# A change to a kernel

A Trainium2 kernel in raw Bass. Each change is traced through the code before it is run; then its result is given, and at the end why.

## The inputs

From the reference program:

~~~python
kernel_name = 'mk_decoder_preln_d1_seqx_r4_8e77e9'
~~~

The reference program's inputs, by name, type and shape:

~~~text
x: float32 [32, 128, 512]
ctx_1024: float32 [32, 128, 256]
fside_BxSx2_0: float32 [32, 128, 2]
L0_attn_Wq: float32 [512, 512]
L0_attn_Wk: float32 [512, 512]
L0_attn_Wv: float32 [512, 512]
L0_attn_Wo: float32 [512, 512]
L0_xattn_Wq: float32 [512, 512]
L0_xattn_Wkv: float32 [256, 1024]
L0_xattn_Wout: float32 [512, 512]
L0_xattn_bout: float32 [512]
L0_ffn_wq_gate: int32 [1408, 512]
L0_ffn_s_gate: float32 [1408]
L0_ffn_wq_up: int32 [1408, 512]
L0_ffn_s_up: float32 [1408]
L0_ffn_wq_down: int32 [512, 1408]
L0_ffn_s_down: float32 [512]
~~~

## The kernel

This version passes the check below. Parts that the changes do not touch are left out, as marked.

~~~python
import math
from contextlib import ExitStack, contextmanager
import numpy as np
import concourse.bass as bass
from concourse import mybir
P = 128
B = 32
D = 512
KT = D // P
CD = 256
CKT = CD // P
H1, DK1 = 16, 32
H2, DK2 = 32, 16
HID = 1408
HT = HID // P
G = 4
TPB = 4
NBLK = B // TPB
EPS = 1e-5
ZERO_POINT = 128.0
# ... lines 21 to 42 left out
def build_decoder(nc, x, ctx_in, pos, consts, wq1, wk1, wv1, wo1, wq2, wkv2, wo2, bout,
# ... lines 44 to 47 left out
    AX = mybir.AxisListType.X
    es = ExitStack()
    with es:
# ... lines 51 to 54 left out
        ffn = ffn_head_layout(shared_f, shared, i32, wg, wu, wd)
        ffn["low_flag"] = low_flag
        ffn["x2_out"] = es.enter_context(nc.semaphore("x2_stored"))
# ... lines 58 to 61 left out
PIECES = [(kind, j, min(2, HT - j)) for j in range(0, HT, 2) for kind in "gud"]
HEAD = 3
# ... lines 64 to 67 left out
def piece_source(n, wg, wu, wd):
    kind, j, m = PIECES[n]
# ... lines 70 to 72 left out
def piece_view(n, flat):
    kind, j, m = PIECES[n]
    return flat.rearrange("p (k n) -> p k n", k=m if kind == "d" else KT)
def two_types(nc, es, name, shape, fp32, fp32r):
    with ExitStack() as first:
        loaded = first.enter_context(nc.sbuf_tensor(f"{name}_loaded", shape, fp32))
    return loaded, es.enter_context(nc.sbuf_tensor(name, shape, fp32r))
# ... lines 80 to 93 left out
def attention_phase(nc, fp32, fp32r, ALU, ACT, AX, x, ctx_in, pos, consts,
                    wq1, wk1, wv1, wo1, wq2, wkv2, wo2, bout, x2_dram, shared_f, shared, ident, mhalf_c, ffn):
    es = ExitStack()
    with es:
        def sb(name, shape, dt=fp32):
            return es.enter_context(nc.sbuf_tensor(name, shape, dt))
        def sem(name):
            return es.enter_context(nc.semaphore(name))
        WSRC = [("q1", wq1, KT, D), ("k1", wk1, KT, D), ("v1", wv1, KT, D), ("kv2", wkv2, CKT, 2 * D),
                ("o1", wo1, KT, D), ("q2", wq2, KT, D), ("o2", wo2, KT, D)]
        WHI = {n: shared[:, 2 * i, :].rearrange("p (k m) -> p k m", k=KT) for i, (n, _, _, _) in enumerate(WSRC[:3])}
        WLO = {n: shared[:, 2 * i + 1, :].rearrange("p (k m) -> p k m", k=KT) for i, (n, _, _, _) in enumerate(WSRC[:3])}
# ... lines 106 to 129 left out
        v2e, v2o = sb("v2e", [P, H2 // 2, 2, DK2]), sb("v2o", [P, H2 // 2, 2, DK2])
        prob = sb("prob", [P, G, G, P])
        probT = sb("probT", [P, G, G, P])
        nmax = sb("nmax", [P, G, G])
# ... lines 134 to 136 left out
        rT1, rT2 = sb("rT1", [P, D]), sb("rT2", [P, D])
        cn, cn_h, cn_l = sb("cn", [P, KT, P]), sb("cn_h", [P, KT, P], fp32r), sb("cn_l", [P, KT, P], fp32r)
# ... lines 139 to 147 left out
        fve, fr0, fnt = sb("fve", [P, TPB]), sb("fr0", [P, TPB]), sb("fnt", [P, 4, TPB])
# ... lines 149 to 152 left out
        bank = [es.enter_context(nc.psum_tensor(f"bank{n}", [P, 512], fp32)) for n in range(8)]
        S = bank[0:G]
        PA, PB, PC, TC = bank[4:8]
        FZ = S
# ... lines 157 to 162 left out
        mv_r = {n: sem(f"mean_var{n}_ready") for n in (1, 2)}
        ve_r = {n: sem(f"var_eps{n}_ready") for n in (1, 2)}
        rs_r = {n: sem(f"rough_rstd{n}_ready") for n in (1, 2)}
        z_r = {n: sem(f"z{n}_ready") for n in (1, 2)}
# ... lines 167 to 170 left out
        NAMES = ("q1", "k1", "q2", "k2")
        pj = {n: sem(f"proj_{n}_done") for n in NAMES + ("v1", "v2", "o1", "o2")}
        ab = {n: sem(f"rope_{n}_products") for n in NAMES}
        rot = {n: sem(f"rope_{n}_ready") for n in NAMES}
        rT_d = {n: sem(f"{n}_transposed") for n in NAMES}
        rT_r = {n: sem(f"{n}T_ready") for n in NAMES}
        k2T_c = sem("k2T_copied")
        v1_r, v2_r = sem("v1_ready"), sem("v2_ready")
        s_done = {n: sem(f"scores{n}_done") for n in (1, 2)}
        nmax_r = {n: sem(f"nmax{n}_ready") for n in (1, 2)}
        p_r = {n: sem(f"prob{n}_ready") for n in (1, 2)}
        pT_d = {n: sem(f"prob{n}T_done") for n in (1, 2)}
# ... lines 183 to 205 stand in the diff
                eng.wait_ge(s, value)
        def is_first(q):
            return isinstance(q, int) and q == 0
        def kind(u):
            return int(u[0])
        def nth(u, q):
            return q if u == "1" else 2 * q + (u == "2b")
        def head(u, c, i):
            if u == "1":
                return G * i + c
            j, odd = 2 * (u == "2b") + i // 2, i % 2
            return 2 * (G * j + c) + odd
# ... lines 218 to 220 left out
        L, M, N = B - 1, B - 2, B - 3
# ... lines 222 to 231 left out
        def _(sp):
            sp.dma_start(xA[:, :], x[0, :, :]).then_inc(x_in, 16)
            for n, (name, src, k, m) in enumerate(WSRC):
# ... lines 235 to 239 left out
                sp.dma_start(whole(name), src.rearrange("(k p) n -> p k n", p=P)).then_inc(w_in[name], 16)
# ... lines 241 to 243 left out
            def turn(sq, cq, nx, nz, oq):
                if sq is not None and cq is not None and not isinstance(sq, int):
                    sp.wait_ge(rng_r, cq - 1)
                    for n in range(3):
                        sp.dma_start(window[:, n, :], ffn["rows"][n][:, bass.ds((cq - 2) * STEP, WINDOW)]).then_inc(rng_in, 16)
# ... lines 249 to 268 left out
            def load_ffn_head():
                sp.wait_ge(rng_p, 1)
                sp.dma_start(rng_line[:, :], rng_col[:, :]).then_inc(rng_row, 16)
                sp.wait_ge(pj["v1"], B)
                sp.wait_ge(x2_out, 16 * (B - 3))
                sp.dma_start(ffn["xn"], block_rows(x2_dram, 0)).then_inc(f_xn, 16)
                for n in range(HEAD):
                    sp.dma_start(ffn["raw"][n], ffn["source"][n]).then_inc(f_w[n], 16)
            schedule(turn, sp.Fori, last)
        @block.gpsimd
        def _(pool):
# ... lines 280 to 282 left out
            pool.memset(v2e[:, :, :, :], 0.0).then_inc(c_zero, 1)
            pool.memset(v2o[:, :, :, :], 0.0).then_inc(c_zero, 1)
            pool.memset(mhalf_c[:, :], -0.5).then_inc(c_zero, 1)
# ... lines 286 to 289 left out
            for r in range(G):
                rows = slice(32 * r, 32 * (r + 1))
                pool.wait_ge(c_ready, r + 1)
                pool.affine_select(out=causal[rows, :, :], in_=causal[rows, :, :], compare_op=ALU.is_ge, fill=NEG,
                                   base=0, pattern=[[32, G], [-1, P]], channel_multiplier=1).then_inc(c_ready, 1)
            pool.wait_ge(c_ready, G + 1)
            pool.affine_select(out=ident_b[:, :], in_=ident_b[:, :], compare_op=ALU.not_equal, fill=1.0,
                               base=0, pattern=[[-1, P]], channel_multiplier=1).then_inc(c_ready, 1)
            def rough_rstd(n, q):
                pool.wait_ge(ve_r[n], q + 1)
                pool.tensor_tensor(r0[n][:, :], ve[n][:, :], mhalf_c[:, 0:1], ALU.pow).then_inc(rs_r[n], 1)
# ... lines 301 to 303 left out
            def spread(n, q, r, tile, h, w):
                wait(pool, ri_d[n], q)
                pool.wait_ge(ri_r[n], q + 1)
                pool.tensor_tensor(tile[:, :, :], r[:, :].unsqueeze(2).to_broadcast([P, h, w]),
                                   one_c[:, :].unsqueeze(2).to_broadcast([P, h, w]), ALU.mult).then_inc(rb_r[n], 1)
            def split_ctx(q):
                pool.wait_ge(cx_in, 16 * (q + 1))
                wait(pool, pj["v2"], q)
                pool.tensor_tensor(cxT_h[:, :, :], cx[:, :, :], one_c[:, :].unsqueeze(2).to_broadcast([P, CKT, P]),
                                   ALU.mult).then_inc(cxT_hi, 1)
                pool.wait_ge(cxT_hi, q + 1)
                pool.tensor_tensor(cxT_l[:, :, :], cx[:, :, :], cxT_h[:, :, :], ALU.subtract).then_inc(cxT_lo, 1)
            def key_pairs(q):
                pool.wait_ge(k2T_c, q + 1)
                keys = RA["k2"][:, :].rearrange("p (k t) -> p k t", k=KT)
                for n in range(2):
                    mask = cst[:, 2 * DK1 + n:2 * DK1 + n + 1].unsqueeze(2).to_broadcast([P, KT, P])
                    last = pool.tensor_tensor(kT2[:, :, n, :], keys, mask, ALU.mult)
                last.then_inc(rT_r["k2"], 1)
            def add_bias(q):
                pool.wait_ge(x1_r, q + 1)
                wait(pool, x2_r, q)
                pool.tensor_tensor(x1B[:, :], x1A[:, :], bout_b[:, :], ALU.add).then_inc(x1b_r, 1)
            def last():
                ctx_low(2, N)
                rope_sum("q2", M)
                spread(1, L, rinv1, rbc1, H1, DK1)
                split_ctx(L)
                add_bias(M)
# ... lines 333 to 342 stand in the diff
                ctx_low(2, L)
            def ctx_low(n, q):
                pool.wait_ge(cn_r[n], q + 1)
                pool.tensor_tensor(cn_l[:, :, :], cn[:, :, :], cn_h[:, :, :], ALU.subtract).then_inc(cn_lo[n], 1)
            def turn(sq, cq, nx, nz, oq):
                if is_first(nx):
                    rope_sum("q1", nx)
                    rope_sum("k1", nx)
                if is_first(sq):
                    split_ctx(sq)
# ... lines 353 to 384 left out
        def _(pe):
# ... lines 386 to 389 left out
            def project(dst, th, tl, name, k, cols=slice(0, D), lo_ready=None, fresh=False):
                hi, lo = WHI[name], WLO[name]
# ... lines 392 to 404 left out
            def scores1():
# ... lines 406 to 415 left out
                last.then_inc(s_done[1], 1)
            def scores2(u, groups=range(G)):
                for i in range(2):
                    j = 2 * (u == "2b") + i
                    for g in groups:
                        rows = slice(2 * DK2 * g, 2 * DK2 * (g + 1))
                        last = nc.tensor.matmul(S[g][:, 2 * P * i:2 * P * (i + 1)], qT2[rows, j, :],
                                                kT2[rows, j, :, :].rearrange("p e t -> p (e t)"),
                                                start=True, stop=True, skip_group_check=True)
                last.then_inc(s_done[2], 1)
            def transpose_prob(u, q):
                k = kind(u)
                for swap in range(2):
                    for pair in range(2):
                        if swap == 0:
                            pe.wait_ge(p_r[k], G * nth(u, q) + 2 * pair + 2)
                        else:
                            pe.wait_ge(cross_d[k], 2 * nth(u, q) + pair + 1)
                        pe.sem_inc(gate, 1)
                        for i in range(G):
                            for half, rows in enumerate(HALVES):
                                c = 2 * pair + (half ^ swap)
                                last = nc.tensor.transpose(S[c][:, i * P + rows.start:i * P + rows.stop],
                                                           prob[rows, c, i, :], ident[rows, rows])
                        if swap == 0:
# ... lines 441 to 446 stand in the diff
            def attend1():
                for j in range(KT):
                    for c in range(G):
                        h = head("1", c, j)
                        last = nc.tensor.matmul(PC[DK1 * c:DK1 * (c + 1), j * P:(j + 1) * P], v1[:, DK1 * h:DK1 * (h + 1)],
                                                probT[:, c, j, :], start=True, stop=True, skip_group_check=True)
                last.then_inc(av_d[1], 1)
            def attend2(u, dst=PB):
                for i in range(2):
                    j = 2 * (u == "2b") + i
                    for odd, v in enumerate((v2e, v2o)):
                        for g in range(G):
                            last = nc.tensor.matmul(dst[2 * DK2 * g:2 * DK2 * (g + 1), j * P:(j + 1) * P],
                                                    v[:, G * j + g, :, :].rearrange("p a d -> p (a d)"), probT[:, g, 2 * i + odd, :],
                                                    start=(j == 0 and odd == 0), stop=(odd == 1), skip_group_check=True)
                last.then_inc(av_d[2], 1)
            def columns(t):
                return lambda j: t[:, j * P:(j + 1) * P]
            def transpose_z1(q, dst=PC):
# ... lines 466 to 474 left out
            def project_q1(nx):
                pe.wait_ge(zT_hi[1], nx + 1)
                project(PA, z1T_h, z1T_l, "q1", KT, lo_ready=(zT_lo[1], nx + 1)).then_inc(pj["q1"], 1)
# ... lines 478 to 480 left out
            def project_k1(q):
                pe.wait_ge(rT_r["q1"], q + 1)
                project(PA, z1T_h, z1T_l, "k1", KT).then_inc(pj["k1"], 1)
            def first_projections():
                pe.wait_ge(zT_hi[1], 1)
                project(PA, z1T_h, z1T_l, "q1", KT, lo_ready=(zT_lo[1], 1), fresh=True).then_inc(pj["q1"], 1)
                project(TC, z1T_h, z1T_l, "k1", KT, fresh=True).then_inc(pj["k1"], 1)
                pe.wait_ge(zT_lo[1], 1)
                project(PC, z1T_h, z1T_l, "v1", KT, fresh=True).then_inc(pj["v1"], 1)
# ... lines 490 to 492 left out
                transpose4(TC, columns(RA["k1"])).then_inc(rT_d["k1"], 1)
            def turn(sq, cq, nx, nz, oq):
# ... lines 495 to 505 left out
                if is_first(sq):
# ... lines 507 to 510 left out
                    project(PB, cxT_h, cxT_l, "kv2", CKT, slice(0, D), fresh=True).then_inc(pj["k2"], 1)
                if has_o:
# ... lines 513 to 517 left out
                    transpose4(TC, columns(rbc2[:, :, :].rearrange("p h d -> p (h d)"))).then_inc(ri_d[2], 1)
                if has_c:
# ... lines 520 to 523 left out
                    project(PA, z2T_h, z2T_l, "q2", KT, lo_ready=(zT_lo[2], cq + 1), fresh=is_first(cq)).then_inc(pj["q2"], 1)
                if has_o:
                    pe.wait_ge(cn_r[2], oq + 1)
                    project(PB, cn_h, cn_l, "o2", KT, lo_ready=(cn_lo[2], oq + 1), fresh=is_first(oq)).then_inc(pj["o2"], 1)
                if is_first(cq):
                    project(TC, cxT_h, cxT_l, "kv2", CKT, slice(D, 2 * D)).then_inc(pj["v2"], 1)
# ... lines 530 to 534 left out
                if has_c and not is_first(cq):
                    if has_o:
                        pe.wait_ge(riT_r[2], oq + 1)
                    project(TC, cxT_h, cxT_l, "kv2", CKT, slice(D, 2 * D)).then_inc(pj["v2"], 1)
# ... lines 539 to 550 left out
                if has_s:
                    pe.wait_ge(rb_r[1], sq + 1)
                    if has_c:
                        pe.wait_ge(v2_r, cq + 1)
                    transpose4(TC, columns(rbc1[:, :, :].rearrange("p h d -> p (h d)"))).then_inc(ri_d[1], 1)
# ... lines 556 to 560 left out
                if has_s:
                    pe.wait_ge(cn_r[1], sq + 1)
                    project(PC, cn_h, cn_l, "o1", KT, lo_ready=(cn_lo[1], sq + 1), fresh=is_first(sq)).then_inc(pj["o1"], 1)
# ... lines 564 to 567 left out
                if has_s and has_c:
                    pe.wait_ge(cxT_lo, sq + 1)
                    pe.wait_ge(riT_r[1], sq + 1)
                    project(TC, cxT_h, cxT_l, "kv2", CKT, slice(0, D)).then_inc(pj["k2"], 1)
# ... lines 572 to 576 left out
                if has_c:
                    if has_o:
                        pe.wait_ge(x2_r, oq + 1)
                    pe.wait_ge(v2_r, cq + 1)
# ... lines 581 to 585 left out
                if has_s:
                    pe.wait_ge(rot["k2"], sq + 1)
                    if is_first(sq):
                        pe.wait_ge(riT_r[1], 1)
                    transpose4(TC, columns(RA["k2"])).then_inc(rT_d["k2"], 1)
# ... lines 591 to 595 left out
                if has_n:
                    project_v1(range(V1_SPLIT, len(V1_STEPS))).then_inc(pj["v1"], 1)
                if has_s:
                    pe.wait_ge(z_r[2], sq + 1)
                    pe.wait_ge(k2T_c, sq + 1)
                    transpose4(TC, columns(z2)).then_inc(zT_d[2], 1)
# ... lines 602 to 604 left out
            def transpose_reciprocals(n, q):
                tile = (rbc1, rbc2)[n - 1]
                pe.wait_ge(rb_r[n], q + 1)
                transpose4(TC, columns(tile[:, :, :].rearrange("p h d -> p (h d)"))).then_inc(ri_d[n], 1)
            def project_q2(q):
                pe.wait_ge(zT_hi[2], q + 1)
                project(PA, z2T_h, z2T_l, "q2", KT, lo_ready=(zT_lo[2], q + 1)).then_inc(pj["q2"], 1)
            def project_o2(q):
                pe.wait_ge(cn_r[2], q + 1)
                project(PB, cn_h, cn_l, "o2", KT, lo_ready=(cn_lo[2], q + 1)).then_inc(pj["o2"], 1)
# ... lines 615 to 617 left out
            def transpose_bank(u, q, c):
                pe.wait_ge(p_r[kind(u)], G * nth(u, q) + c + 1)
                transpose4(S[c], lambda i: prob[:, c, i, :]).then_inc(pT_d[kind(u)], 1)
            def last():
# ... lines 622 to 626 left out
                pe.wait_ge(zT_hi[2], M + 1)
                pe.wait_ge(zT_lo[2], M + 1)
# ... lines 629 to 633 left out
                pe.wait_ge(riT_r[2], N + 1)
                project(TC, cxT_h, cxT_l, "kv2", CKT, slice(D, 2 * D)).then_inc(pj["v2"], 1)
                collect("1", L)
                pe.wait_ge(v1_r, L + 1)
                attend1()
                pe.wait_ge(v2_r, M + 1)
                transpose_reciprocals(1, L)
                pe.wait_ge(rT_r["q2"], M + 1)
                pe.wait_ge(rT_r["k2"], M + 1)
                scores2("2a")
                pe.wait_ge(cxT_lo, L + 1)
                project(PA, cxT_h, cxT_l, "kv2", CKT, slice(0, D)).then_inc(pj["k2"], 1)
                pe.wait_ge(cn_r[1], L + 1)
                project(PC, cn_h, cn_l, "o1", KT, lo_ready=(cn_lo[1], L + 1)).then_inc(pj["o1"], 1)
                pe.wait_ge(rot["k2"], L + 1)
                pe.wait_ge(riT_r[1], L + 1)
                transpose4(TC, columns(RA["k2"])).then_inc(rT_d["k2"], 1)
                transpose_prob("2a", M)
                pe.wait_ge(x1_r, L + 1)
                pe.wait_ge(z_r[2], L + 1)
                transpose4(PC, columns(z2)).then_inc(zT_d[2], 1)
                collect("2a", M)
                scores2("2b")
# ... lines 657 to 686 stand in the diff
                transpose_ffn_head()
                pe.wait_ge(rng_flag, 1)
                ffn["some_low"] = pe.value_load(ffn["low_flag"][0:1, 0:1], min_val=0, max_val=1)
                pe.wait_ge(x2_r, M + 1)
                project_o2(L)
            def transpose_ffn_head():
                pe.wait_ge(f_z, 1)
                for k in range(KT):
                    for s in range(TPB):
                        last = nc.tensor.transpose(FZ[k][:, s * P:(s + 1) * P], ffn["xn"][:, s, k * P:(k + 1) * P], ident[:, :])
                    last.then_inc(f_zT, 1)
# ... lines 698 to 701 left out
        def _(act):
            def split_high(names):
                for name in names:
                    act.wait_ge(w_in[name], 16)
                    nc.scalar.activation(WHI[name][:, :, :], whole(name), ACT.Copy).then_inc(w_hi, 1)
            def flat(t):
                return t[:, :, :].rearrange("p k t -> p (k t)")
            def z1T_high(q, src=PC):
                act.wait_ge(zT_d[1], q + 1)
                nc.scalar.activation(flat(z1T_h), src[:, :], ACT.Copy).then_inc(zT_hi[1], 1)
            def exponentials(u, q, banks=range(G)):
                rs = (rsum1, rsum2)[kind(u) - 1]
                if u != "2b" and 0 in banks:
                    wait(act, ri_r[kind(u)], q)
                for c in banks:
                    act.wait_ge(nmax_r[kind(u)], G * nth(u, q) + c + 1)
                    for i in range(G):
                        h = head(u, c, i)
                        last = nc.scalar.activation(prob[:, c, i, :], S[c][:, i * P:(i + 1) * P], ACT.Exp,
                                                    bias=nmax[:, c, i:i + 1], accum_out=rs[:, h:h + 1])
                    last.then_inc(p_r[kind(u)], 1)
            def copy_reciprocals(n, q):
                act.wait_ge(ri_d[n], q + 1)
                nc.scalar.activation((rT1, rT2)[n - 1][:, :], TC[:, :], ACT.Copy).then_inc(riT_r[n], 1)
            def copy_v2(q, src):
                act.wait_ge(pj["v2"], q + 1)
                v2p = src[:, :].rearrange("p (g a d) -> p g a d", a=2, d=DK2)
                nc.scalar.activation(v2e[:, :, 0, :], v2p[:, :, 0, :], ACT.Copy)
                nc.scalar.activation(v2o[:, :, 1, :], v2p[:, :, 1, :], ACT.Copy).then_inc(v2_r, 1)
            def copy_q2(q):
                act.wait_ge(rT_d["q2"], q + 1)
                nc.scalar.activation(flat(qT2), PA[:, :], ACT.Copy).then_inc(rT_r["q2"], 1)
            def last():
                exponentials("1", L, (0,))
                copy_reciprocals(2, N)
                exponentials("1", L, (1, 2, 3))
                copy_q2(M)
                odd_copies("1", L)
                copy_v2(M, TC)
                copy_reciprocals(1, L)
                split_ffn_piece(0)
                exponentials("2a", M)
                odd_copies("2a", M)
                act.wait_ge(zT_d[2], L + 1)
# ... lines 746 to 771 stand in the diff
                    nc.scalar.activation(probT[:, c, :, :].rearrange("p g t -> p (g t)"), S[c][:, :], ACT.Copy).then_inc(pTo_r[kind(u)], 1)
            def copy_v1(q):
                act.wait_ge(pj["v1"], q + 1)
                nc.scalar.activation(v1[:, :], PC[:, :], ACT.Copy).then_inc(v1_r, 1)
            def turn(sq, cq, nx, nz, oq):
                has_s, has_c, has_n, has_o = sq is not None, cq is not None, nx is not None, oq is not None
                if has_s:
                    exponentials("1", sq, (0,))
                if has_o:
                    copy_reciprocals(2, oq)
                if has_s:
                    exponentials("1", sq, (1, 2, 3))
                if has_c:
                    copy_q2(cq)
                if has_s:
                    odd_copies("1", sq)
                if has_c:
                    copy_v2(cq, TC)
                    exponentials("2a", cq, (0,))
                if has_s:
                    copy_reciprocals(1, sq)
# ... lines 793 to 806 left out
                if has_n:
                    act.wait_ge(rT_d["k1"], nx + 1)
                    nc.scalar.activation(flat(kT1), (TC if is_first(nx) else PA)[:, :], ACT.Copy).then_inc(rT_r["k1"], 1)
# ... lines 810 to 813 left out
                if has_s:
                    act.wait_ge(zT_d[2], sq + 1)
                    nc.scalar.activation(flat(z2T_h), TC[:, :], ACT.Copy).then_inc(zT_hi[2], 1)
# ... lines 817 to 831 left out
        def _(dve):
# ... lines 833 to 837 left out
            def flat(t):
                return t[:, :, :].rearrange("p k t -> p (k t)")
# ... lines 840 to 855 left out
            def rope(n, q, src, w, cos, sin, scale):
                h = D // w
                dve.wait_ge(pj[n], q + 1)
# ... lines 859 to 867 left out
                nc.vector.scalar_tensor_tensor(
                    out=RA[n][:, :].rearrange("p (h j) -> p h j", j=w), in0=src[:, :].rearrange("p (h j) -> p h j", j=w),
                    scalar=scale, in1=cos.to_broadcast([P, h, w]), op0=ALU.mult, op1=ALU.mult)
                last = nc.vector.scalar_tensor_tensor(
                    out=RB[n][:, :].rearrange("p (h j e) -> p h j e", j=w // 2, e=2),
                    in0=src[:, :].rearrange("p (h j e) -> p h j e", j=w // 2, e=2)[:, :, :, ::-1], scalar=scale,
                    in1=sin.rearrange("p o (j e) -> p o j e", e=2).to_broadcast([P, h, w // 2, 2]),
                    op0=ALU.mult, op1=ALU.mult)
                last.then_inc(ab[n], 1)
            def ffn_statistics(tiles):
                dve.wait_ge(f_xn, 16)
                for s in tiles:
                    last = nc.vector.bn_stats(fst[:, s, :], ffn["xn"][:, s, :])
                link(last)
            def ffn_aggregate():
                for s in range(TPB):
                    last = nc.vector.bn_aggr(fmv[:, s, :], fst[:, s, :])
# ... lines 885 to 896 stand in the diff
                last.then_inc(f_z, 1)
# ... lines 898 to 904 stand in the diff
            def row_maxima(u, q, banks):
                for c in banks:
                    dve.wait_ge(s_done[kind(u)], nth(u, q) + 1)
                    nc.vector.tensor_reduce(out=nmax[:, c, :], in_=S[c][:, :].rearrange("p (g k) -> p g k", g=G),
                                            op=ALU.max, axis=AX, negate=True).then_inc(nmax_r[kind(u)], 1)
            def even_copies(u, q):
                for c in (0, 2):
                    dve.wait_ge(pT_d[kind(u)], G * nth(u, q) + c + 2)
                    nc.vector.tensor_copy(probT[:, c, :, :].rearrange("p g t -> p (g t)"), S[c][:, :]).then_inc(pTe_r[kind(u)], 1)
            def z1T_low(q, src=PC):
                dve.wait_ge(zT_hi[1], q + 1)
                low(z1T_l, src[:, :], z1T_h, zT_lo[1])
            def row_sums(q):
                dve.wait_ge(p_r[1], G * (q + 1))
                wait(dve, rb_r[1], q)
                nc.vector.reciprocal(rinv1[:, :], rsum1[:, :]).then_inc(ri_r[1], 1)
            def row_sums2(q):
                dve.wait_ge(p_r[2], 2 * G * (q + 1))
                wait(dve, rb_r[2], q)
                nc.vector.reciprocal(rinv2[:, :], rsum2[:, :]).then_inc(ri_r[2], 1)
            def context1(q):
                dve.wait_ge(riT_r[1], q + 1)
                dve.wait_ge(av_d[1], q + 1)
                normalise_ctx(1, PC, rT1)
            def context2(q, src):
                dve.wait_ge(riT_r[2], q + 1)
                dve.wait_ge(av_d[2], 2 * q + 2)
                normalise_ctx(2, src, rT2)
            def add_self(q):
                dve.wait_ge(pj["o1"], q + 1)
                dve.wait_ge(xb_in, 16 * (q + 1))
                wait(dve, x1b_r, q)
                nc.vector.tensor_tensor(x1A[:, :], PC[:, :], xB[:, :], ALU.add).then_inc(x1_r, 1)
            def add_cross(q):
                dve.wait_ge(pj["o2"], q + 1)
                dve.wait_ge(x1b_r, q + 1)
                wait(dve, x2_out, 16 * q)
                nc.vector.tensor_tensor(x2[:, :], PB[:, :], x1B[:, :], ALU.add).then_inc(x2_r, 1)
            def key_pairs(q):
                dve.wait_ge(rT_d["k2"], q + 1)
                nc.vector.tensor_scalar(kT2[:, :, 0, :], TC[:, :].rearrange("p (k t) -> p k t", k=KT), even, None, ALU.mult)
                nc.vector.tensor_scalar(kT2[:, :, 1, :], TC[:, :].rearrange("p (k t) -> p k t", k=KT), odd, None, ALU.mult)\
                    .then_inc(rT_r["k2"], 1)
# ... lines 948 to 958 stand in the diff
                context2(N, PB)
                rope("q2", M, PA, DK2, *axial(M), DK2 ** -0.5)
                ffn_statistics((0, 1))
                add_cross(N)
# ... lines 963 to 1002 stand in the diff
                even_copies("1", 0)
            def axial(q):
                return cos2[:, bass.ds(q, 1), :], sin2[:, bass.ds(q, 1), :]
            def turn(sq, cq, nx, nz, oq):
                has_s, has_c, has_n, has_o = sq is not None, cq is not None, nx is not None, oq is not None
                in_loop = has_c and not isinstance(cq, int)
                if in_loop:
                    small["base"], small["n"] = small["n"] - 2 * LOOP_STEPS + LOOP_STEPS * cq, 0
                if is_first(nx):
                    rope("q1", nx, PA, DK1, cos1, sin1, DK1 ** -0.5)
                    split_low(EARLY[2:])
                    rope("k1", nx, TC, DK1, cos1, sin1, 1.0)
                if has_s:
                    row_maxima("1", sq, range(G))
# ... lines 1017 to 1023 left out
                if has_c:
                    rope("q2", cq, PA, DK2, *axial(cq), DK2 ** -0.5)
# ... lines 1026 to 1046 left out
                if in_loop:
                    dve.wait_ge(rng_in, 48 * (cq - 1))
                    nc.vector.tensor_reduce(out=rng[:, bass.ds(cq - 2, 1)], in_=window[:, :, :].rearrange("p a n -> p (a n)"),
                                            op=ALU.max, axis=AX, apply_absolute_value=True).then_inc(rng_r, 1)
# ... lines 1051 to 1070 left out
                if has_s:
                    dve.wait_ge(rT_d["k2"], sq + 1)
                    nc.vector.tensor_copy(RA["k2"][:, :], TC[:, :]).then_inc(k2T_c, 1)
# ... lines 1074 to 1091 left out
            def rotary_angles():
# ... lines 1093 to 1107 left out
                nc.vector.tensor_scalar(ang_c[:, :], ang_c[:, :], -1.0, math.pi / 2, ALU.mult, ALU.add).then_inc(tab, 1)
# ... lines 1109 to 1133 left out
            def reduce_windows():
                dve.wait_ge(rng_r, TURNS + 1)
                nc.vector.tensor_reduce(out=rng_col[:, :], in_=rng[:, :], op=ALU.max, axis=AX).then_inc(rng_p, 1)
            def raise_flag():
                dve.wait_ge(rng_row, 16)
                nc.vector.tensor_reduce(out=rng_max[:, :], in_=rng_line[:, :], op=ALU.max, axis=AX).then_inc(rng_m, 1)
                dve.wait_ge(rng_m, 1)
                nc.vector.tensor_scalar(ffn["low_flag"][:, :], rng_max[:, :], EXACT, None, ALU.is_gt).then_inc(rng_flag, 1)
# ... lines 1142 to 1144 left out
def ffn_phase(nc, fp32, fp32r, i32, ALU, ACT, x2_dram, wg, sg, wu, su, wd, sd, out, ident, mhalf, ffn):
    es = ExitStack()
    with es:
        def sb(name, shape, dt=fp32):
            return es.enter_context(nc.sbuf_tensor(name, shape, dt))
        def sem(name):
            return es.enter_context(nc.semaphore(name))
        T = TPB * P
        hi, lo, raw = list(ffn["hi"]), list(ffn["lo"]), [None] * HEAD
# ... lines 1154 to 1163 left out
        zT_h, zT_l = ffn["zT_h"], ffn["zT_l"]
# ... lines 1165 to 1171 left out
        bank = [es.enter_context(nc.psum_tensor(f"fbank{n}", [P, 512], fp32)) for n in range(8)]
# ... lines 1173 to 1199 left out
        def _(sp):
# ... lines 1201 to 1203 left out
            def load_pieces(a, b):
                for n in range(a, b):
                    sp.dma_start(raw[n], piece_source(n, wg, wu, wd)).then_inc(w_in[n], 16)
            load_pieces(HEAD, 3 * HEAD)
            sp.wait_ge(ffn["x2_out"], 16 * B)
# ... lines 1209 to 1221 left out
        def _(pool):
            def rough_rstd(q):
                pool.wait_ge(ve_r, q + 1)
                pool.tensor_tensor(r0[:, :], ve[:, :], mhalf[:, :], ALU.pow).then_inc(rs_r, 1)
# ... lines 1226 to 1310 left out
        def _(act):
            def split_hi(n):
                act.wait_ge(w_in[n], 16)
                nc.scalar.activation(hi[n], raw[n], ACT.Copy, bias=-ZERO_POINT).then_inc(w_hi, 1)
            def zT_high(k, nb):
                act.wait_ge(zT_d, KT * nb + k + 1)
                nc.scalar.activation(zT_h[:, k, :], TZ[k][:, :], ACT.Copy).then_inc(zT_hr, 1)
            def program(nb, nx, first):
                for j in range(HT):
# ... lines 1320 to 1328 left out
                    nc.scalar.activation(h_h[j % 2][:, :], h[j % 2][:, :], ACT.Copy).then_inc(hh_r, 1)
# ... lines 1330 to 1338 left out
        def _(dve):
            def split_lo(n):
                dve.wait_ge(w_hi, n - HEAD + 1)
                nc.vector.scalar_tensor_tensor(out=lo[n], in0=raw[n], scalar=ZERO_POINT, in1=hi[n],
                                               op0=ALU.subtract, op1=ALU.subtract).then_inc(w_lo, 1)
# ... lines 1344 to 1356 left out
            def normalise(q):
                dve.wait_ge(rs_r, q + 1)
                nc.vector.tensor_tensor(nt[:, 0, :], ve[:, :], r0[:, :], ALU.mult).then_inc(dstep, 1)
                dve.wait_ge(dstep, NSTEP * q + 2)
                nc.vector.tensor_tensor(nt[:, 1, :], nt[:, 0, :], r0[:, :], ALU.mult).then_inc(dstep, 1)
                dve.wait_ge(dstep, NSTEP * q + 3)
                nc.vector.tensor_scalar(nt[:, 2, :], nt[:, 1, :], -0.5, 1.5, ALU.mult, ALU.add).then_inc(dstep, 1)
                dve.wait_ge(dstep, NSTEP * q + 4)
                nc.vector.tensor_tensor(nt[:, 3, :], nt[:, 2, :], r0[:, :], ALU.mult).then_inc(rstd_r, 1)
# ... lines 1366 to 1370 left out
            def zT_low(k, q):
                dve.wait_ge(zT_hr, KT * q + k + 1)
                nc.vector.tensor_tensor(zT_l[:, k, :], TZ[k][:, :], zT_h[:, k, :], ALU.subtract).then_inc(zT_lr, 1)
            def program(nb, nx, first):
                for j in range(HT):
# ... lines 1376 to 1379 left out
                    nc.vector.scalar_tensor_tensor(out=h[j % 2][:, :], in0=UP[j % 2][:, :], scalar=su_c[:, j:j + 1],
                                                   in1=sil[j % 2][:, :], op0=ALU.mult, op1=ALU.mult).then_inc(h_r, 1)
                    dve.wait_ge(hh_r, HT * nb + j + 1)
                    nc.vector.tensor_tensor(h_l[j % 2][:, :], h[j % 2][:, :], h_h[j % 2][:, :], ALU.subtract).then_inc(hl_r, 1)
# ... lines 1384 to 1401 left out
                nc.vector.scalar_tensor_tensor(out=lo[n], in0=ffn["raw"][n], scalar=ZERO_POINT, in1=hi[n],
                                               op0=ALU.subtract, op1=ALU.subtract).then_inc(w_lo, 1)
# ... lines 1404 to 1429 left out
~~~

## The check

Each version is built for the chip and then run in the instruction-level simulator with its race detector on. The run must end, and the outputs must be finite and agree with the reference within bounds. A version can fail by a data race, a semaphore race, a deadlock, NaN or inf, wrong values, a read of memory that it has not written, or a refusal by the build. The simulator fills memory that was never written with NaN and refuses most reads of bytes that still belong to an earlier tile.

## Change 1, to the kernel above

~~~diff
--- before.py
+++ after.py
@@ -183,23 +183,22 @@
         cross_d = {n: sem(f"prob{n}T_first_quarters_done") for n in (1, 2)}
         pTe_r = {n: sem(f"prob{n}T_even_ready") for n in (1, 2)}
         pTo_r = {n: sem(f"prob{n}T_odd_ready") for n in (1, 2)}
+        pTb_r = [sem(f"prob2T_bank{c}_ready") for c in range(G)]
         av_d = {n: sem(f"attn_out{n}_done") for n in (1, 2)}
         ri_r = {n: sem(f"rinv{n}_ready") for n in (1, 2)}
         rb_r = {n: sem(f"rinv{n}_spread") for n in (1, 2)}
         ri_d = {n: sem(f"rinv{n}T_done") for n in (1, 2)}
         riT_r = {n: sem(f"rinv{n}T_ready") for n in (1, 2)}
         cn_r = {n: sem(f"ctxn{n}_ready") for n in (1, 2)}
-        cn_hi = {n: sem(f"ctxn{n}_hi_ready") for n in (1, 2)}
         cn_lo = {n: sem(f"ctxn{n}_lo_ready") for n in (1, 2)}
         x1_r, x1b_r, x2_r, x2_out = sem("x1_ready"), sem("x1_bout_ready"), sem("x2_ready"), ffn["x2_out"]
         dstep, gate = sem("vector_small_step"), sem("tensor_gate")
         aggr = sem("vector_aggregates")
         f_xn, f_w = sem("ffn_x2_loaded"), [sem(f"ffn_piece{n}_loaded") for n in range(HEAD)]
-        f_hi = sem("ffn_piece_hi_ready")
         f_mv, f_ve, f_rs, f_z = sem("ffn_mean_var_ready"), sem("ffn_var_eps_ready"), sem("ffn_rough_rstd_ready"), sem("ffn_z_ready")
         rng_in, rng_r = sem("range_window_loaded"), sem("range_window_reduced")
         rng_p, rng_row, rng_m, rng_flag = sem("range_partitions_ready"), sem("range_row_loaded"), sem("range_max_ready"), sem("low_flag_ready")
-        f_zT, f_zTh, f_zTl = sem("ffn_zT_done"), sem("ffn_zT_hi_ready"), sem("ffn_zT_lo_ready")
+        f_zT, f_zTh = sem("ffn_zT_done"), sem("ffn_zT_hi_ready")
         block = es.enter_context(nc.Block())
         def wait(eng, s, value):
             if not isinstance(value, int) or value > 0:
@@ -333,10 +332,10 @@
                 ctx_low(1, L)
                 rope_sum("k2", L)
                 rough_rstd(2, L)
+                pool.wait_ge(f_ve, 1)
+                pool.tensor_tensor(fr0[:, :], fve[:, :], mhalf_c[:, :], ALU.pow).then_inc(f_rs, 1)
                 rope_sum("q2", L)
                 spread(2, M, rinv2, rbc2, H2, DK2)
-                pool.wait_ge(f_ve, 1)
-                pool.tensor_tensor(fr0[:, :], fve[:, :], mhalf_c[:, :], ALU.pow).then_inc(f_rs, 1)
                 ctx_low(2, M)
                 spread(2, L, rinv2, rbc2, H2, DK2)
                 add_bias(L)
@@ -441,6 +440,9 @@
                             last.then_inc(cross_d[k], 1)
                         else:
                             last.then_inc(pT_d[k], 2)
+            def collect_pair(u, q, n):
+                for c in (2 * n, 2 * n + 1):
+                    pe.wait_ge(pTb_r[c], nth(u, q) - nth("2b", M) + 1)
             def collect(u, q):
                 pe.wait_ge(pTe_r[kind(u)], 2 * nth(u, q) + 2)
                 pe.wait_ge(pTo_r[kind(u)], 2 * nth(u, q) + 2)
@@ -657,30 +659,37 @@
                 project_q2(L)
                 pe.wait_ge(x2_r, N + 1)
                 attend2("2a")
+                transpose_bank("2b", M, 0)
                 pe.wait_ge(zT_lo[2], L + 1)
                 project(PC, cxT_h, cxT_l, "kv2", CKT, slice(D, 2 * D)).then_inc(pj["v2"], 1)
-                transpose_prob("2b", M)
+                transpose_bank("2b", M, 1)
+                transpose_bank("2b", M, 2)
                 transpose_q2(L)
-                collect("2b", M)
+                transpose_bank("2b", M, 3)
+                collect_pair("2b", M, 0)
                 pe.wait_ge(rT_r["q2"], L + 1)
                 pe.wait_ge(rT_r["k2"], L + 1)
-                scores2("2a")
+                scores2("2a", (0, 1))
+                collect_pair("2b", M, 1)
                 attend2("2b")
+                scores2("2a", (2, 3))
                 transpose_reciprocals(2, M)
                 transpose_bank("2a", L, 0)
                 transpose_bank("2a", L, 1)
-                for c in range(G):
-                    pe.wait_ge((pTe_r, pTo_r)[c % 2][2], 2 * nth("2a", L) + c // 2 + 1)
-                    scores2("2b", (c,))
-                    if c + 2 < G:
-                        transpose_bank("2a", L, c + 2)
+                collect_pair("2a", L, 0)
+                scores2("2b", (0, 1))
+                transpose_bank("2a", L, 2)
+                transpose_bank("2a", L, 3)
+                collect_pair("2a", L, 1)
+                scores2("2b", (2, 3))
                 pe.wait_ge(v2_r, L + 1)
                 attend2("2a", PC)
                 transpose_bank("2b", L, 0)
                 project_o2(M)
                 for c in (1, 2, 3):
                     transpose_bank("2b", L, c)
-                collect("2b", L)
+                collect_pair("2b", L, 0)
+                collect_pair("2b", L, 1)
                 attend2("2b", PC)
                 pe.wait_ge(riT_r[2], M + 1)
                 transpose_reciprocals(2, L)
@@ -746,26 +755,25 @@
                 nc.scalar.activation(flat(z2T_h), PC[:, :], ACT.Copy).then_inc(zT_hi[2], 1)
                 split_ffn_piece(1)
                 exponentials("2b", M)
-                odd_copies("2b", M)
                 copy_q2(L)
+                copy_bank("2b", M, 3)
                 split_ffn_piece(2)
-                exponentials("2a", L, (0,))
-                act.wait_ge(av_d[2], 2 * M + 2)
-                copy_v2(L, PC)
-                copy_reciprocals(2, M)
-                exponentials("2a", L, (1, 2, 3))
+                exponentials("2a", L)
                 exponentials("2b", L)
-                odd_copies("2b", L)
+                copy_bank("2b", L, 3)
                 copy_reciprocals(2, L)
                 for k in range(KT):
                     act.wait_ge(f_zT, k + 1)
                     nc.scalar.activation(ffn["zT_h"][:, k, :], FZ[k][:, :], ACT.Copy).then_inc(f_zTh, 1)
             def split_ffn_piece(n):
                 act.wait_ge(f_w[n], 16)
-                nc.scalar.activation(ffn["hi"][n], ffn["raw"][n], ACT.Copy, bias=-ZERO_POINT).then_inc(f_hi, 1)
+                nc.scalar.activation(ffn["hi"][n], ffn["raw"][n], ACT.Copy, bias=-ZERO_POINT)
             def copy_q1(q):
                 act.wait_ge(rT_d["q1"], q + 1)
                 nc.scalar.activation(flat(qT1), PA[:, :], ACT.Copy).then_inc(rT_r["q1"], 1)
+            def copy_bank(u, q, c):
+                act.wait_ge(pT_d[kind(u)], G * nth(u, q) + c + 1)
+                nc.scalar.activation(probT[:, c, :, :].rearrange("p g t -> p (g t)"), S[c][:, :], ACT.Copy).then_inc(pTb_r[c], 1)
             def odd_copies(u, q):
                 for c in (1, 3):
                     act.wait_ge(pT_d[kind(u)], G * nth(u, q) + c + 1)
@@ -885,12 +893,13 @@
                 last.then_inc(f_mv, 1)
                 dve.wait_ge(f_mv, 1)
                 nc.vector.tensor_scalar(fve[:, :], fmv[:, :, 1], EPS, None, ALU.add).then_inc(f_ve, 1)
-            def ffn_normalise():
+            def ffn_scales():
                 dve.wait_ge(f_rs, 1)
                 link(nc.vector.tensor_tensor(fnt[:, 0, :], fve[:, :], fr0[:, :], ALU.mult))
                 link(nc.vector.tensor_tensor(fnt[:, 1, :], fnt[:, 0, :], fr0[:, :], ALU.mult))
                 link(nc.vector.tensor_scalar(fnt[:, 2, :], fnt[:, 1, :], -0.5, 1.5, ALU.mult, ALU.add))
                 link(nc.vector.tensor_tensor(fnt[:, 3, :], fnt[:, 2, :], fr0[:, :], ALU.mult))
+            def ffn_normalise():
                 for s in range(TPB):
                     last = nc.vector.tensor_scalar(ffn["xn"][:, s, :], ffn["xn"][:, s, :], fmv[:, s, 0:1], fnt[:, 3, s:s + 1],
                                                    ALU.subtract, ALU.mult)
@@ -898,7 +907,7 @@
             cos1, sin1 = cst[:, 0:DK1].unsqueeze(1), cst[:, DK1:2 * DK1].unsqueeze(1)
             even, odd = cst[:, 2 * DK1:2 * DK1 + 1], cst[:, 2 * DK1 + 1:2 * DK1 + 2]
             def normalise_ctx(n, src, r):
-                nc.vector.tensor_tensor(flat(cn_h), src[:, :], r[:, :], ALU.mult).then_inc(cn_hi[n], 1)
+                nc.vector.tensor_tensor(flat(cn_h), src[:, :], r[:, :], ALU.mult)
                 nc.vector.tensor_tensor(flat(cn), src[:, :], r[:, :], ALU.mult).then_inc(cn_r[n], 1)
             def low(dst, src, hi, s):
                 nc.vector.tensor_tensor(flat(dst), src, flat(hi), ALU.subtract).then_inc(s, 1)
@@ -948,11 +957,18 @@
             def copy_bank(u, q, c):
                 dve.wait_ge(pT_d[kind(u)], G * nth(u, q) + c + 1)
                 nc.vector.tensor_copy(probT[:, c, :, :].rearrange("p g t -> p (g t)"), S[c][:, :])\
-                    .then_inc((pTe_r, pTo_r)[c % 2][kind(u)], 1)
-            def maxima_of_bank(u, q, c):
-                dve.wait_ge(s_done[kind(u)], nth(u, q) + c + 1)
-                nc.vector.tensor_reduce(out=nmax[:, c, :], in_=S[c][:, :].rearrange("p (g k) -> p g k", g=G),
-                                        op=ALU.max, axis=AX, negate=True).then_inc(nmax_r[kind(u)], 1)
+                    .then_inc(pTb_r[c], 1)
+            def maxima_of_pair(u, q, n):
+                dve.wait_ge(s_done[2], 2 * M + 2 + 2 * (u == "2b") + n + 1)
+                for c in (2 * n, 2 * n + 1):
+                    nc.vector.tensor_reduce(out=nmax[:, c, :], in_=S[c][:, :].rearrange("p (g k) -> p g k", g=G),
+                                            op=ALU.max, axis=AX, negate=True).then_inc(nmax_r[2], 1)
+            def copy_v2(q, src):
+                dve.wait_ge(pj["v2"], q + 1)
+                dve.wait_ge(av_d[2], 2 * q)
+                v2p = src[:, :].rearrange("p (g a d) -> p g a d", a=2, d=DK2)
+                nc.vector.tensor_copy(v2e[:, :, 0, :], v2p[:, :, 0, :])
+                nc.vector.tensor_copy(v2o[:, :, 1, :], v2p[:, :, 1, :]).then_inc(v2_r, 1)
             def last():
                 reduce_windows()
                 row_maxima("1", L, range(G))
@@ -963,40 +979,47 @@
                 row_sums(L)
                 even_copies("1", L)
                 ffn_statistics((2, 3))
+                row_maxima("2a", M, (0, 1))
                 context1(L)
-                row_maxima("2a", M, (0, 1))
+                row_maxima("2a", M, (2, 3))
                 rope("k2", L, PA, DK2, *axial(L), 1.0)
-                row_maxima("2a", M, (2, 3))
                 add_self(L)
                 dve.wait_ge(x1_r, L + 1)
                 statistics(2, x1A, L)
+                ffn_aggregate()
                 normalise(2, x1A, z2, L)
                 even_copies("2a", M)
                 dve.wait_ge(zT_hi[2], L + 1)
                 low(z2T_l, PC[:, :], z2T_h, zT_lo[2])
+                ffn_scales()
                 row_maxima("2b", M, range(G))
                 rope("q2", L, PA, DK2, *axial(L), DK2 ** -0.5)
                 key_pairs(L)
-                ffn_aggregate()
-                even_copies("2b", M)
+                for c in (0, 1, 2):
+                    copy_bank("2b", M, c)
                 row_sums2(M)
+                maxima_of_pair("2a", L, 0)
+                copy_v2(L, PC)
+                maxima_of_pair("2a", L, 1)
                 raise_flag()
-                row_maxima("2a", L, range(G))
                 copy_bank("2a", L, 0)
+                copy_bank("2a", L, 1)
+                maxima_of_pair("2b", L, 0)
+                ffn_normalise()
+                copy_bank("2a", L, 2)
+                copy_bank("2a", L, 3)
+                maxima_of_pair("2b", L, 1)
+                dve.wait_ge(ri_d[2], M + 1)
+                nc.vector.tensor_copy(rT2[:, :], TC[:, :]).then_inc(riT_r[2], 1)
                 context2(M, PB)
-                for c in (1, 2, 3):
-                    copy_bank("2a", L, c)
-                    maxima_of_bank("2b", L, c - 1)
-                maxima_of_bank("2b", L, 3)
-                ffn_normalise()
+                for c in (0, 1, 2):
+                    copy_bank("2b", L, c)
                 row_sums2(L)
-                copy_bank("2b", L, 0)
                 add_cross(M)
-                copy_bank("2b", L, 2)
                 context2(L, PC)
                 for k in range(KT):
                     dve.wait_ge(f_zTh, k + 1)
-                    nc.vector.tensor_tensor(ffn["zT_l"][:, k, :], FZ[k][:, :], ffn["zT_h"][:, k, :], ALU.subtract).then_inc(f_zTl, 1)
+                    nc.vector.tensor_tensor(ffn["zT_l"][:, k, :], FZ[k][:, :], ffn["zT_h"][:, k, :], ALU.subtract)
                 add_cross(L)
             def first_copies():
                 row_sums(0)
~~~

### Trace

1. The hunks, in order.
 - Semaphores: `pTb_r` (4) is added; `cn_hi` (2), `f_hi` and `f_zTl` are dropped. The net count is 0.
 - Pool `last`: the `fr0` power moves ahead of `rope_sum("q2", L)`.
 - PE: `collect_pair` is new. `last` transposes 2b M bank by bank and issues the last scores in pairs (S[0..3], PB, PC, TC).
 - ACT `last`: `copy_v2(L, PC)` and `copy_reciprocals(2, M)` leave, and bank 3 copies of 2b arrive.
 - DVE: `ffn_scales` is split off, `maxima_of_pair` and `copy_v2` are new, an `rT2` copy is added, and `last` is reordered.

2. Constants: L=31, M=30, N=29; nth is 60 for 2a M, 61 for 2b M, 62 for 2a L, 63 for 2b L.
 `transpose_bank` adds 1 to `pT_d[2]` per bank, so 2b M takes it from 244 to 248, the same total as `transpose_prob`. `copy_bank` waits 4·61+c+1 = 245..248, and PE transposes in the order 0,1,2,3. The counts agree.
 `cross_d[2]` is used only by `transpose_prob`, whose last call of kind 2 is 2a M, so no later wait is starved.

3. `s_done[2]`: after 2b M it is 62. The split calls give 2a L 63 and 64, 2b L 65 and 66. `maxima_of_pair` waits `2 * M + 2 + 2 * (u == "2b") + n + 1`: 63, 64, 65, 66. Each value matches its pair. `nmax_r[2]` still gains four per unit in bank order, as `exponentials` expects.

4. `pTb_r[c]`: `collect_pair` waits nth−61+1, so 1 for 2b M, 2 for 2a L, 3 for 2b L. For c=0..2 DVE makes all three increments. For c=3 ACT makes the first, DVE the second, ACT the third. Can those swap? DVE's second needs `pT_d` ≥ 252, which PE reaches after `collect_pair("2b", M, 1)`; ACT's third needs 256, which follows `collect_pair("2a", L, 1)`. The increments are chained by waits.

5. S banks. `scores2("2a", (0, 1))` overwrites S[0], S[1] after `collect_pair("2b", M, 0)`, so both copies are out; (2,3) follows pair 1. 2b L does the same behind the 2a L pairs. The FFN transposes into S follow both 2b L pairs. Maxima and exponentials of a bank precede its transpose through `nmax_r` and `p_r`. No two engines meet in a bank.

6. SBUF reuse. Does 2b M bank 0 overwrite `probT` under `attend2("2a")`? Its transpose is issued after that attend, and matmuls complete in program order according to the Trainium skill's TensorE page; the copy waits for the transpose. The 2a L copies likewise follow `attend2("2b")`. For `nmax`, `row_sums2(M)` waits `p_r[2]` ≥ 248, all 2b M exponentials, before any 2a L maximum. The 2b L maxima follow transposes that waited for the 2a L exponentials. `rsum2`: exponentials 2a L wait `ri_r[2]` ≥ 31, which `row_sums2(M)` supplies. Closed.

7. `copy_v2(L, PC)` is now on DVE. It waits `pj["v2"]` ≥ 32 and `av_d[2]` ≥ 62, both attends of M, so v2e and v2o are free. PC was filled by the project after `zT_lo[2]`; PC is next written by `attend2("2a", PC)`, after `v2_r` ≥ 32. `v2_r` now gets 31 from ACT and 32 from DVE; PE waited for 31 before M's attends, which precede DVE's copy. VectorE may read PSUM and write SBUF, so the operands are legal.

8. The `rT2` copy on DVE waits `ri_d[2]` ≥ 31, reads TC, and raises `riT_r[2]` to 31; `context2(M, PB)` waits for that value, which covers the same-engine read. TC is next written by `transpose_reciprocals(2, L)` after `pe.wait_ge(riT_r[2], M + 1)`. ACT later writes rT2 for L: could `context2(M)` still be reading? PE passed `cn_r[2]` ≥ 31 in `project_o2(M)` before the L transpose, and ACT waits `ri_d[2]` ≥ 32. The VectorE queue is strict FIFO, so the first normalise read precedes the second. Closed.

9. Deadlock walk. DVE holds at pair 0 (63), needing PE past `collect_pair("2b", M, 0)`; the copies of banks 0 to 2 are earlier on DVE. Then `copy_v2` needs `attend2("2b")`, hence bank 3 from ACT, which needs only the exponentials of 2b M, `copy_q2(L)` and the transpose. `transpose_q2` needs the rope, earlier on DVE, and the pool sum. Pool waits `f_ve` from `ffn_aggregate`, now before `normalise(2, ...)`; pool's `rough_rstd(2, L)` comes first, so `normalise` and `ffn_scales` are both served. `row_maxima("2a", M, ...)` ahead of `context1(L)` needs scores that PE issues before its `cn_r[1]` wait. The later chain (pair 65, copies 2 and 3, pair 66, `rT2`, `context2(M)`, then 2b L copies) finds PE at bank 0 of 2b L and then `project_o2(M)`, whose inputs DVE and pool have already been given. `ri_d[2]` = 31 needs pool's `spread(2, M)`, fed by `row_sums2(M)`. No cycle appears.

10. FFN pieces. `ffn_scales` ends in `link`, and the last `link` must already cover the read of `fnt[:, 3, ...]` by `ffn_normalise`, as it did when adjacent; the body of `link` is left out. `fmv` is covered by the `f_mv` wait, `fr0` by `f_rs`. bn_stats of all four tiles precede the aggregate.

11. Dropped increments. `cn_h` readers wait `cn_r` printed on the next DVE instruction, later in the FIFO. `hi` and `zT_l` are read in the next phase, after the Block ends; `zT_l` is also followed by `add_cross(L)` with `x2_r`. No printed line waits on a removed name; omitted lines cannot be checked.

12. `context2` rewrites `cn`/`cn_h`: for M, `add_self(L)` waited `pj["o1"]`; for L, `add_cross(M)` waited `pj["o2"]`, and those projects took `cn_lo`, so the pool reads are done. PB accumulation for 2b M follows 2a M with no other PB write between; PC likewise for L.

13. The riskiest new access is the DVE overwrite of v2e/v2o and the `rT2` hand-over between engines. They are closed by `dve.wait_ge(av_d[2], 2 * q)` and by PE's wait for `cn_r[2]` ≥ 31 in `project_o2(M)`. What remains is unseen code around `link` and the Block end. The forecast is a pass.

Verdict before the run: it passes the check (chance of passing: 83 in 100).

### Result

The version passed the check.

## Why change 1 passed

A near version failed with a semaphore race:

~~~text
SemaphoreRace: PE (I-2502) waits for semaphore $175 prob2T_odd_ready >= 123, which can be met by DVE (I-4116) (incremented it to 123) and also by Activation (I-3255) (incremented it to 124): on hardware the wait may pass after either.
~~~

From that version to this one (the hunks that bear on the fault; 4 others are left out):

~~~diff
--- before.py
+++ after.py
@@ -184,4 +184,5 @@
         pTe_r = {n: sem(f"prob{n}T_even_ready") for n in (1, 2)}
         pTo_r = {n: sem(f"prob{n}T_odd_ready") for n in (1, 2)}
+        pTb_r = [sem(f"prob2T_bank{c}_ready") for c in range(G)]
         av_d = {n: sem(f"attn_out{n}_done") for n in (1, 2)}
         ri_r = {n: sem(f"rinv{n}_ready") for n in (1, 2)}
@@ -443,6 +442,6 @@
                             last.then_inc(pT_d[k], 2)
             def collect_pair(u, q, n):
-                pe.wait_ge(pTe_r[kind(u)], 2 * nth(u, q) + n + 1)
-                pe.wait_ge(pTo_r[kind(u)], 2 * nth(u, q) + n + 1)
+                for c in (2 * n, 2 * n + 1):
+                    pe.wait_ge(pTb_r[c], nth(u, q) - nth("2b", M) + 1)
             def collect(u, q):
                 pe.wait_ge(pTe_r[kind(u)], 2 * nth(u, q) + 2)
@@ -690,5 +689,6 @@
                 for c in (1, 2, 3):
                     transpose_bank("2b", L, c)
-                collect("2b", L)
+                collect_pair("2b", L, 0)
+                collect_pair("2b", L, 1)
                 attend2("2b", PC)
                 pe.wait_ge(riT_r[2], M + 1)
@@ -757,9 +757,9 @@
                 exponentials("2b", M)
                 copy_q2(L)
-                odd_copies("2b", M, (3,))
+                copy_bank("2b", M, 3)
                 split_ffn_piece(2)
                 exponentials("2a", L)
                 exponentials("2b", L)
-                odd_copies("2b", L, (3,))
+                copy_bank("2b", L, 3)
                 copy_reciprocals(2, L)
                 for k in range(KT):
@@ -768,10 +768,13 @@
             def split_ffn_piece(n):
                 act.wait_ge(f_w[n], 16)
-                nc.scalar.activation(ffn["hi"][n], ffn["raw"][n], ACT.Copy, bias=-ZERO_POINT).then_inc(f_hi, 1)
+                nc.scalar.activation(ffn["hi"][n], ffn["raw"][n], ACT.Copy, bias=-ZERO_POINT)
             def copy_q1(q):
                 act.wait_ge(rT_d["q1"], q + 1)
                 nc.scalar.activation(flat(qT1), PA[:, :], ACT.Copy).then_inc(rT_r["q1"], 1)
-            def odd_copies(u, q, banks=(1, 3)):
-                for c in banks:
+            def copy_bank(u, q, c):
+                act.wait_ge(pT_d[kind(u)], G * nth(u, q) + c + 1)
+                nc.scalar.activation(probT[:, c, :, :].rearrange("p g t -> p (g t)"), S[c][:, :], ACT.Copy).then_inc(pTb_r[c], 1)
+            def odd_copies(u, q):
+                for c in (1, 3):
                     act.wait_ge(pT_d[kind(u)], G * nth(u, q) + c + 1)
                     nc.scalar.activation(probT[:, c, :, :].rearrange("p g t -> p (g t)"), S[c][:, :], ACT.Copy).then_inc(pTo_r[kind(u)], 1)
@@ -955,5 +958,5 @@
                 dve.wait_ge(pT_d[kind(u)], G * nth(u, q) + c + 1)
                 nc.vector.tensor_copy(probT[:, c, :, :].rearrange("p g t -> p (g t)"), S[c][:, :])\
-                    .then_inc((pTe_r, pTo_r)[c % 2][kind(u)], 1)
+                    .then_inc(pTb_r[c], 1)
             def maxima_of_pair(u, q, n):
                 dve.wait_ge(s_done[2], 2 * M + 2 + 2 * (u == "2b") + n + 1)
~~~

It could most easily have broken where banks 1 and 3 of unit 2b M are copied by different engines: DVE takes banks 0, 1 and 2, ACT takes bank 3.

The near version's `collect_pair` waited `pTo_r` at `2 * nth(u, q) + n + 1`: with nth 61 and n 0, 123. That count stood at 122 after 61 units of two. DVE's copy of bank 1 and ACT's `odd_copies("2b", M, (3,))` both raised it, and nothing ordered the two. The message names that: DVE to 123, Activation to 124, so the wait may pass after either. On the early pass, `scores2("2a", (0, 1))` could overwrite S[1] before its copy.

Here `pe.wait_ge(pTb_r[c], nth(u, q) - nth("2b", M) + 1)` counts one bank alone, at 1, 2 and 3. DVE makes all three increments for banks 0 to 2. Bank 3 is raised by ACT, DVE, ACT; PE's waits at 1 and 2 come before the transposes that release the next copy, so those increments are ordered.

The rule, that no wait may be met by an increment that it does not count and that is ordered neither after the wait nor after the increments it counts, fits the message. In the old kernel `odd_copies("2b", M)` on ACT raised both `pTo_r` increments of 2b M, so one engine stood behind that wait.

The trace in hindsight. The forecast was right. Step 4 decided it: it asked whether bank 3's two engines can swap and chained the increments through `pT_d` at 252 and 256, which recount as 4·62+4 and 4·63+4. Steps 2, 3 and 7 recount too: 245 to 248, 63 to 66, 31 then 32.

Step 10 rests on the left-out body of `link`, and step 11 on omitted lines and the Block's end. The pass settles both doubts in the simulator. Steps 8 and 11 also lean on VectorE's queue order with no wait between neighbouring instructions; for the chip the pass settles nothing there.

To carry over. When copies of several banks are split between two engines, check for each wait whether an increment that it does not count, from either engine, is ordered neither after the wait nor after the increments it counts; a semaphore per bank, with successive increments chained through the waiter, closes it.
